# A change to a kernel

A Trainium2 kernel in raw Bass. Each change is traced through the code before it is run; then its result is given, and at the end why.

## The kernel

This version passes the check below. Parts that the changes do not touch are left out, as marked.

~~~python
from contextlib import ExitStack
import numpy as np
import concourse.bass as bass
from concourse import mybir
F32 = mybir.dt.float32
F32R = mybir.dt.float32r
I32 = mybir.dt.int32
ALU = mybir.AluOpType
ACT = mybir.ActivationFunctionType
P = 128
D = 256
KD = D // P
H = 4
# ... lines 14 to 24 left out
X1T_LAG, DOWN_LAG = 3, 6
WARM_UP = 8
FFN_LAG = 4
NATURAL = 2 * TS
FFN_PARTS = 6
PACKED = NATURAL + 1
CHUNKED = PACKED - 1
BLOCK = 32
def rope_tables():
# ... lines 34 to 44 left out
    for a in range(2):
        for e in range(2):
            rows = slice(a * DK + e * (DK // 2), a * DK + (e + 1) * (DK // 2))
# ... lines 48 to 52 left out
def build_block(nc, xT, x, w_proj, w_o, gn, w_ffn, rope, rope_by_row, out):
    tokens = x.shape[0]
    NT = tokens // P
    NSEQ = NT // TS
    LAST = NT + DOWN_LAG + 2
    with ExitStack() as ctx:
# ... lines 59 to 62 left out
        def sem(name):
            return ctx.enter_context(nc.semaphore(name))
        NF = KD * 2 * HID + HB * D
        NFP = FFN_PARTS
        LINE = 16
        wp_hi = sb("wp_hi", [P, 3, KD, 512], F32R)
        wp_lo = sb("wp_lo", [P, 3, KD, 512], F32R)
# ... lines 70 to 75 left out
        x1T_hi = sb("x1T_hi", [P, 2, KD, 2 * P], F32R)
        x1T_lo = sb("x1T_lo", [P, 2, KD, 2 * P], F32R)
        wo_raw = sb("wo_raw", [P, H, D])
        wf_int = sb("wf_int", [P, NF], I32)
# ... lines 80 to 87 left out
        xT_raw = sb("xT_raw", [P, 2, KD, 2 * P])
# ... lines 89 to 96 left out
        xT_hi = sb("xT_hi", [P, 2, KD, 2 * P], F32R)
        xT_lo = sb("xT_lo", [P, 2, KD, 2 * P], F32R)
# ... lines 99 to 114 left out
        wide_parts = sb("wide_parts", [P, 1])
        wide_flag = sb("wide_flag", [P, 1], I32)
        ms = sb("ms", [P, 2, H])
        ms_eps = sb("ms_eps", [P, 2, H])
        rms = sb("rms", [P, 2, H])
        st1 = sb("st1", [P, 6])
        mv1 = sb("mv1", [P, 2])
        ve1 = sb("ve1", [P, 1])
        rs1 = sb("rs1", [P, 1])
        st2 = sb("st2", [P, 2, 6])
        mv2 = sb("mv2", [P, 2, 2])
        ve2 = sb("ve2", [P, 2, 1])
        rs2 = sb("rs2", [P, 2, 1])
        wp_raw = wf_int[:, 0:3 * KD * 512].bitcast(F32).rearrange("p (c k n) -> p c k n", c=3, k=KD)
        z2 = wo_raw[:, 0:2, :]
        state = states[:, 0]
        act_g, h_full, x2, x1_late = (
# ... lines 132 to 137 stand in the diff
            shift = 3 * LINE if c * NF // NFP >= KD * 2 * HID else 0
            return slice(c * NF // NFP + shift, (c + 1) * NF // NFP + shift)
        def gate_up(w, k, kind, hb):
            at = (k * 2 + kind) * HID + hb * P
            return w[:, at:at + P]
        def down_w(w, hb):
            at = KD * 2 * HID + 3 * LINE + hb * D
            return w[:, at:at + D]
        b_rows = [bank("b_rows0"), bank("b_rows1")]
        b_turn = bank("b_turn")
        b_head = [bank("b_head0"), bank("b_head1")]
        b_state = bank("b_state")
        b_ffn = [bank("b_ffn0"), bank("b_ffn1")]
        wp_in = [sem(f"wp_in{c}") for c in range(3 * KD)]
        wo_in, gn_in = sem("wo_in"), sem("gn_in")
        wf_in = [sem(f"wf_in{c}") for c in range(NFP)]
        rope_in = [sem(f"rope_in{t}") for t in range(TS)]
        rope_q_in = [sem(f"rope_q_in{r}") for r in range(2)]
        xT_in = [sem(f"xT_in{r}") for r in range(2)]
        x_in = [sem(f"x_in{r}") for r in range(2)]
        ones_filled, consts, chunk_filled = sem("ones_filled"), sem("consts"), sem("chunk_filled")
        wp_high, wp_split = sem("wp_high"), sem("wp_split")
        wo_scaled, wo_high, wo_split = sem("wo_scaled"), sem("wo_high"), sem("wo_split")
        filled, wf_high, wf_split = sem("filled"), sem("wf_high"), sem("wf_split")
        low_squared, wide_summed, wide_known = sem("low_squared"), sem("wide_summed"), sem("wide_known")
        xT_high, xT_first, xT_split = sem("xT_high"), sem("xT_first"), sem("xT_split")
        qk_done, v_done, g_done = sem("qk_done"), sem("v_done"), sem("g_done")
        rot_parts, rotated = sem("rot_parts"), sem("rotated")
        k_parts, q_cosines = sem("k_parts"), sem("q_cosines")
        q_parts, q_rotated = sem("q_parts"), sem("q_rotated")
# ... lines 168 to 173 stand in the diff
        state_half, state_kept = sem("state_half"), sem("state_kept")
        update_done, mid_kept, next_kept, recalled = sem("update_done"), sem("mid_kept"), sem("next_kept"), sem("recalled")
        squared, ms_ready, rms_ready, y_ready = sem("squared"), sem("ms_ready"), sem("rms_ready"), sem("y_ready")
        yT_done, yT_high, yT_split = sem("yT_done"), sem("yT_high"), sem("yT_split")
        wo_done, z1_ready, z1_stats, z1_moments = sem("wo_done"), sem("z1_ready"), sem("z1_stats"), sem("z1_moments")
        z1_var, z1_rstd, x1_ready = sem("z1_var"), sem("z1_rstd"), sem("x1_ready")
        x1T_done, x1T_high, x1T_split = sem("x1T_done"), sem("x1T_high"), sem("x1T_split")
        ffn_done = [sem(f"ffn_done{j}") for j in range(3)]
        silu_done = [sem(f"silu_done{j}") for j in range(3)]
        h_ready = [sem(f"h_ready{j}") for j in range(3)]
        h_high = [sem(f"h_high{j}") for j in range(3)]
        h_split = [sem(f"h_split{j}") for j in range(3)]
        down_done, z2_ready, z2_stats, z2_moments = sem("down_done"), sem("z2_ready"), sem("z2_stats"), sem("z2_moments")
        z2_var, z2_rstd, x2_ready = sem("z2_var"), sem("z2_rstd"), sem("x2_ready")
        last_centred, last_half, last_stored = sem("last_centred"), sem("last_half"), sem("last_stored")
        last_var, last_rstd = sem("last_var"), sem("last_rstd")
        stored = [sem(f"stored{r}") for r in range(2)]
        def half(h):
            return slice((h % 2) * DK, (h % 2 + 1) * DK)
        def at(n, lag):
            s = n + lag
            return s, s // TS, s % TS
        def chunked(n):
            return CHUNKED <= n < NT - 1
# ... lines 198 to 201 left out
        def update_bank(s, t, j):
            return b_state[:, 0:2 * DV] if j == 0 else x1_bank(s, t)[:, 256:256 + 2 * DV]
# ... lines 204 to 212 left out
        def update_of(n, a):
            return b_state[:, 0:256] if a == 0 else x1_bank(*at(n, 1)[::2])[:, 256:512]
        def nexts_to(n):
            return 3 * ((n - CHUNKED) // TS) + min(n % TS + 1, TS - 1)
        def x1_of(n):
            return x1[:, n % 4, :] if n // 4 % 2 == 0 else x1_late[:, n % 4, :]
        def ffn_at(b, j):
            return LAST_FFN_BANKS.get((b, j), (3 * b + j) % 2)
        def ffn_before(b, j):
            if (b, j) in LAST_FFN_BANKS:
                same = [x for x, place in LAST_FFN_BANKS.items() if place == ffn_at(b, j)]
                i = same.index((b, j))
                if i > 0:
                    return same[i - 1]
                return (NT - 2, 1) if ffn_at(b, j) == (3 * (NT - 2) + 1) % 2 else (NT - 2, 2)
            return (b, 0) if j == 2 else (b - 1, j + 1)
        def moved(n):
            return PACKED <= n < NT - 1
        def moves(n):
# ... lines 232 to 237 stand in the diff
            return not isinstance(n, int) or lo <= n < NT
        def is_slot(s, n):
            return isinstance(s, int) and s == n
        def ffn_slot(s):
            return not isinstance(s, int) or FFN_LAG <= s < NT + FFN_LAG
        def states_to(q, t):
            return 3 * q + min(t + 1, TS - 1)
        def halves_to(n, q, t):
            return states_to(q, t) - (0 if is_slot(n, 0) else 1)
        def row_bank(t, k):
            return b_rows[(5 * t + k) % 2]
        def x2_of(n, r):
            return v_sb[:, r, 0:D] if isinstance(n, int) and n >= NT - 2 else x2[:, r, :]
        def without_down(s):
            return isinstance(s, int) and s <= DOWN_LAG
        def natural(s):
            return isinstance(s, int) and s < NATURAL
# ... lines 255 to 284 left out
        def x1_bank(s, t):
            return b_head[0] if isinstance(s, int) and s >= NT else b_ffn[(3 * t) % 2]
# ... lines 287 to 299 left out
        def _(sp):
            def load_xT(pair, ring):
                sp.dma_start(xT_raw[:, ring], xT[bass.ds(pair * P, P), :].rearrange("p (k n) -> p k n", k=KD)).then_inc(xT_in[ring], 16)
            def load_x(pair, ring):
                rows = x[bass.ds(pair * 2 * P, 2 * P), :].rearrange("(a p) d -> p a d", p=P)
                sp.dma_start(x_sb[:, 2 * ring:2 * ring + 2, :], rows).then_inc(x_in[ring], 16)
            def load_w_proj(c):
                for k in range(KD):
                    sp.dma_start(wp_raw[:, c, k], w_proj[c, k]).then_inc(wp_in[KD * c + k], 16)
# ... lines 309 to 312 left out
            sp.dma_start(rope_sb[:, 0], rope[0]).then_inc(rope_in[0], 16)
            sp.dma_start(rope_sb[:, 1], rope[1]).then_inc(rope_in[1], 16)
            load_xT(1, 1)
            sp.dma_start(wo_raw[:], w_o).then_inc(wo_in, 16)
            sp.dma_start(gn_sb[:], gn).then_inc(gn_in, 16)
            load_x(0, 0)
            sp.wait_ge(wp_split, 3 * KD)
            for c in range(NFP):
                if c == 1:
                    sp.wait_ge(xT_split, 2)
                    load_xT(2, 0)
                if c == 2:
                    sp.dma_start(rope_sb[:, 2], rope[2]).then_inc(rope_in[2], 16)
                sp.dma_start(wf_int[:, ffn_part(c)], w_ffn[c]).then_inc(wf_in[c], 16)
            sp.dma_start(rope_sb[:, 3], rope[3]).then_inc(rope_in[3], 16)
            load_x(1, 1)
            for r in range(2):
                sp.dma_start(rope_q[:, r], rope_by_row[r]).then_inc(rope_q_in[r], 16)
            def slot(s, q, t):
                ring = t // 2
                pair = 2 * q + t // 2 + 2
                if natural(s) and t % 2 == 1 and not is_slot(s, 1):
                    sp.wait_ge(xT_split, s + 1)
                    load_xT(pair, ring)
                if not natural(s) and t % 2 == 0 and (not isinstance(s, int) or 2 * pair < NT):
                    sp.wait_ge(xT_split, s + 2)
                    load_xT(pair, ring)
                m = s - 3
                if t % 2 == 0 and exists(m) and (not isinstance(s, int) or m + 4 < NT):
                    qm, tm = back(q, t, 3)
                    sp.wait_ge(z1_ready, m + 1)
                    load_x(2 * qm + tm // 2 + 2, tm // 2)
                n = s - DOWN_LAG - 2
                if exists(n):
                    tn = back(q, t, DOWN_LAG + 2)[1]
                    sp.wait_ge(x2_ready, n + 1)
                    if is_slot(n, NT - 1):
                        sp.dma_start(out[n * P:(n + 1) * P, 0:P], x2_of(n, tn % 2)[:, 0:P]).then_inc(stored[tn % 2], 16)
                    else:
                        sp.dma_start(out[bass.ds(n * P, P), :], x2_of(n, tn % 2)).then_inc(stored[tn % 2], 16)
            def move_k(n):
                blocks = k_blocks.rearrange("p (b j c) -> p b j c", b=2, c=BLOCK)
                sp.wait_ge(k_blocked, n - PACKED + 1)
                sp.wait_ge(scores_done, n)
                for i in range(P // BLOCK):
# ... lines 358 to 363 stand in the diff
                for r in range(2):
                    sp.wait_ge(stored[r], 16 * (NT // 2))
# ... lines 366 to 371 stand in the diff
        @block.tensor
        def _(pe):
            def wait_bank(s, k, stages):
                n, banks = len(stages), 2 if len(stages) == len(row_stages) else 1
                for d in range(banks, 6 * n, banks):
                    back_slots, stage = divmod(k - d, n)
                    lag, read = stages[stage]
                    m = s + back_slots - lag
                    if exists(m):
                        pe.wait_ge(read, m + 1)
                        return
            row_stages = [(0, v_copied), (DOWN_LAG + 1, z2_ready), (0, rot_parts), (0, g_gated), (2, z1_ready)]
            first_row_stages = [row_stages[2], row_stages[1], row_stages[0], *row_stages[3:]]
            turn_stages = [(2, yT_split), (0, qkT_kept)]
            def split_product(dst, stat, mov, begun=False, more=False, last_waits=None):
                n = len(stat)
                for i in range(n):
# ... lines 389 to 398 left out
            def projection_passes(dst, stat, mov, whole):
# ... lines 400 to 405 left out
                for c, cols in enumerate((slice(0, 256), slice(256, 512))):
# ... lines 407 to 421 left out
            def project(s, q, t, c, done):
                if not exists(s):
                    return
                ring, at = (t // 2) % 2, (t % 2) * P
                stat = [(xT_hi[:, ring, k, at:at + P], xT_lo[:, ring, k, at:at + P]) for k in range(KD)]
                mov = [(wp_hi[:, c, k, :], wp_lo[:, c, k, :]) for k in range(KD)]
                if is_slot(s, 0) and c == 0:
                    pe.wait_ge(xT_high, 1)
                elif c == (0 if natural(s) else 1):
# ... lines 431 to 433 left out
                elif without_down(s):
# ... lines 435 to 438 left out
                    elif c == 1:
# ... lines 440 to 442 left out
                elif s >= PACKED and c == 1:
# ... lines 444 to 446 left out
                elif s == PACKED:
                    pe.wait_ge(z2_ready, s - 6)
                elif s > PACKED:
                    pe.wait_ge(z1_ready, s - 2)
                elif natural(s):
# ... lines 452 to 455 left out
                if is_slot(s, 0):
                    for k in range(KD):
                        pe.wait_ge(wp_high, KD * c + k + 1)
# ... lines 459 to 462 left out
                        pe.wait_ge(wp_split, KD * c + k + 1)
                        mm = pe.matmul(dst[:], stat[k][0], mov[k][1], start=False, stop=k == KD - 1,
                                       skip_group_check=True)
                elif is_slot(s, 1) and c == 1:
# ... lines 467 to 469 left out
                elif is_slot(s, 1) or c == 2 and natural(s) and s <= FFN_LAG:
# ... lines 471 to 474 left out
            def query_block(dst, pair, block, last_waits=None):
                stat = [(wp_hi[:, 0, k, block * P:(block + 1) * P], wp_lo[:, 0, k, block * P:(block + 1) * P])
                        for k in range(KD)]
                mov = [(xT_hi[:, pair, k, :], xT_lo[:, pair, k, :]) for k in range(KD)]
                return split_product(dst[:, 0:256], stat, mov, last_waits=last_waits)
            def keys_and_queries(s, q, t, last_waits=None):
                if not exists(s):
                    return
                ring, at = (t // 2) % 2, (t % 2) * P
# ... lines 484 to 486 left out
                elif s == PACKED:
# ... lines 488 to 491 left out
                stat = [(xT_hi[:, ring, k, at:at + P], xT_lo[:, ring, k, at:at + P]) for k in range(KD)]
                mov = [(wp_hi[:, 0, k, 256:512], wp_lo[:, 0, k, 256:512]) for k in range(KD)]
# ... lines 494 to 501 left out
            def free_heads(s, q, t):
# ... lines 503 to 508 left out
                elif exists(n - 1) and not is_slot(n, 1):
# ... lines 510 to 515 left out
                elif exists(n - 2):
                    pe.wait_ge(state_kept, states_to(qn, tn) - 1)
                if tn < TS - 1:
# ... lines 519 to 521 left out
                    elif is_slot(s, 3):
                        pe.wait_ge(y_ready, 2)
            def recall_and_score(s, q, t):
                def q_of(n, tn, h):
                    if natural(n):
                        return qkT[half(h), h // 2]
                    return qT[half(h), tn // 2, h // 2, (tn % 2) * P:(tn % 2 + 1) * P]
                n, (qn, tn) = s - 1, back(q, t, 1)
                if exists(n):
                    if natural(s):
                        free_heads(s, q, t)
                    if tn > 0:
                        for h in range(H):
                            for i in range(2):
                                pe.matmul(o_of(n, h)[half(i)], q_of(n, tn, h)[:, half(i)], state[half(h), h // 2],
                                          start=h < 2, stop=False, skip_group_check=True)
                    for h in range(H):
                        for j in range(2):
                            mm = pe.matmul(scores_of(n, h)[half(j)], qkT[half(h), 2 + h // 2, half(j)],
                                           q_of(n, tn, h), start=(tn == 0 and h < 2), stop=True,
                                           skip_group_check=True)
# ... lines 543 to 549 stand in the diff
                        pe.wait_ge(masked, NT)
                        pe.wait_ge(x1T_split, n)
                    elif ffn_slot(s - 1):
                        pe.wait_ge(h_ready[1], s - FFN_LAG)
                        if s >= PACKED and t > 0:
                            pe.wait_ge(next_kept, nexts_to(s - 1))
                    else:
                        pe.wait_ge(y_ready, 2)
                    dst = x1_bank(s, t)
                    for k in range(KD):
                        mm = pe.transpose(dst[:, k * P:(k + 1) * P], x1_of(n)[:, k * P:(k + 1) * P], ident[:])
                    mm.then_inc(x1T_done, 1)
            def retain(s, q, t):
                n, (qn, tn) = s - 1, back(q, t, 1)
                if not exists(n):
                    return
                pe.wait_ge(masked, n + 1)
                pe.wait_ge(v_copied, n + 1)
# ... lines 568 to 607 left out
            def heads_ready(s):
# ... lines 609 to 616 left out
                if m >= CHUNKED:
                    pe.wait_ge(y_ready, m)
                    pe.wait_ge(mid_kept, m - CHUNKED + 1)
# ... lines 620 to 642 left out
            def heads(s):
                n, m = s - 1, s - 2
                if m >= CHUNKED:
                    recall(m)
                for h in range(H):
                    for a in range(2):
                        opened = m >= CHUNKED and (m % TS > 0 or (a + h) % 2 == 1)
# ... lines 650 to 660 left out
                if m >= CHUNKED:
                    pe.wait_ge(scores_done, n + 1)
                    retain_chunks(m)
            def last_recalls():
# ... lines 665 to 676 left out
                pe.wait_ge(next_kept, nexts_to(n - 1))
                recall_beside_scores(0).then_inc(recalled, 1)
                recall(n - 1)
                pe.wait_ge(recalled, 1)
                recall_beside_scores(1).then_inc(scores_done, 1)
                pe.wait_ge(scores_done, n + 1)
                retain_chunks(n - 1)
            def last_retain():
                n = NT - 1
                pe.wait_ge(masked, n + 1)
                for h in range(H):
                    mm = pe.matmul(o_of(n, h), attn[:, h, :], v_sb[:, n % 2, h * DV:(h + 1) * DV],
                                   start=False, stop=True, skip_group_check=True)
                mm.then_inc(o_done, 1)
            def gate_up_block(s, q, t, j, wide, last_waits=None):
                if not ffn_slot(s):
                    return
                f, ring = s - FFN_LAG, ((t - FFN_LAG) // 2) % 2
                hb, dst = 3 * (t % 2) + j, b_ffn[ffn_at(s, j)]
                if j == 0 or s >= NT - 1:
                    behind = 2 if s < NT - 1 or t % 2 == 0 or s == NT - 1 and dst is x1_bank(s, t) else 3
                    pe.wait_ge(x1T_split, s - behind)
# ... lines 699 to 704 stand in the diff
                mov = [(x1T_hi[:, ring, k, :], x1T_lo[:, ring, k, :]) for k in range(KD)]
                for kind in range(2):
                    stat = [(gate_up(wf_hi, k, kind, hb), gate_up(wf_lo, k, kind, hb) if wide else None)
                            for k in range(KD)]
                    mm = split_product(dst[:, kind * 256:(kind + 1) * 256], stat, mov,
                                       last_waits=last_waits if kind == 1 else None)
                mm.then_inc(ffn_done[j], 1)
            def attention_out(s, q, t, free=None, last_waits=None):
                n = s - 2
                if exists(n):
                    pe.wait_ge(yT_split, n + 1)
                    if is_slot(s, 2):
                        pe.wait_ge(wo_split, 1)
                    if without_down(s):
                        pe.wait_ge(rot_parts, s + 1)
                    elif free:
                        pe.wait_ge(*free)
                    elif n + 3 > PACKED:
# ... lines 723 to 728 left out
            def down(s, q, t, wide, parts=(0, 1, 2), free=None, begun=False, more=False):
# ... lines 730 to 732 left out
                ring, at = ((t - DOWN_LAG) // 2) % 2, (t % 2) * P
# ... lines 734 to 738 left out
                for i, j in enumerate(parts):
                    pe.wait_ge(h_split[j], s - FFN_LAG if t % 2 == 0 else s - FFN_LAG - 1)
                    stat = [(h_hi[:, ring, hb, at:at + P], h_lo[:, ring, hb, at:at + P]) for hb in (j, 3 + j)]
# ... lines 742 to 745 left out
            def sum_wide():
                pe.wait_ge(low_squared, NFP)
                pe.wait_ge(x1T_split, 1)
# ... lines 749 to 757 left out
            def to_projections(s, q, t, wide):
# ... lines 759 to 763 left out
                elif not natural(s) and not gate_first(s, t):
# ... lines 765 to 812 left out
            def drain(wide):
# ... lines 814 to 826 left out
                turn_x1(*at(NT - 3, X1T_LAG))
# ... lines 828 to 837 left out
                turn_x1(*at(NT - 2, X1T_LAG))
                gate_up_block(*at(NT + 1, 0), 1, wide)
                gate_up_block(*at(NT + 1, 0), 2, wide)
                turn_x1(*at(NT - 1, X1T_LAG))
# ... lines 842 to 885 left out
        def _(act):
            def split_xT(s, q, t):
                ring, at = t // 2, (t % 2) * P
                act.wait_ge(xT_in[ring], 16 * (q + 1))
                if exists(s - 4):
                    act.wait_ge(g_done, s - 3)
                act.copy(xT_hi[:, ring, :, at:at + P], xT_raw[:, ring, :, at:at + P]).then_inc(xT_high, 1)
            def keep_qk(s, q, t):
                n = s - 1
                if exists(n) and not moved(n):
# ... lines 896 to 899 left out
                    act.copy(qkT[:, first:4], b_turn[:, first * P:512].rearrange("p (b n) -> p b n", n=P)).then_inc(
                        qkT_kept, 1)
            def turn_quarters(dst, src, a):
                low, high = slice(a * DK, a * DK + DK // 2), slice(a * DK + DK // 2, (a + 1) * DK)
                act.copy(dst[low], src[high, 0:256])
                return act.copy(dst[high], src[low, 0:256])
# ... lines 906 to 913 left out
                        last.then_inc(rot_parts, 1)
            def copy_first_q():
                act.wait_ge(q_first_done, 1)
                act.copy(q_first[:], b_turn[:, 0:256]).then_inc(q_first_copied, 1)
            def turn_first_q():
                act.wait_ge(q_first_copied, 1)
                turn_quarters(q_first_turn, q_first, 0)
                turn_quarters(q_first_turn, q_first, 1).then_inc(q_first_turned, 1)
            def copy_v(s, q, t):
                if exists(s):
                    act.wait_ge(v_done, s + 1)
                    if exists(s - 2):
                        act.wait_ge(o_done, s - 1)
                        if s < PACKED:
                            act.wait_ge(state_done, states_to(*back(q, t, 2)))
                    act.copy(v_sb[:, t % 2], v_bank(s, t)[:]).then_inc(v_copied, 1)
            def split_x1T(s, q, t):
# ... lines 931 to 941 stand in the diff
                    if exists(s - 4):
                        act.wait_ge(y_ready, s - 3)
                    if not chunked(s):
                        act.activation(g_sb[:, t], g_bank(s, t)[:], ACT.Silu).then_inc(g_gated, 1)
                        return
                    by_head = lambda ap: ap.rearrange("p (c a n) -> p a c n", a=2, n=DV)
                    src, dst = by_head(g_bank(s, t)[:]), by_head(g_sb[:, t])
                    act.activation(dst[:, 0], src[:, 0], ACT.Silu)
                    for a in range(2):
                        last = act.activation(dst[half(1 - a), 1], src[half(a), 1], ACT.Silu)
                    last.then_inc(g_gated, 1)
            def split_y(s, q, t):
                n = s - 2
                if exists(n):
                    act.wait_ge(yT_done, n + 1)
                    if exists(n - 1):
                        act.wait_ge(wo_done, n)
                    act.copy(yT_hi[:], b_turn[:]).then_inc(yT_high, 1)
# ... lines 960 to 979 left out
            def split_h(s, t, j):
# ... lines 981 to 986 left out
                act.copy(h_hi[:, ((t - FFN_LAG) // 2) % 2, hb], h_full[:, u]).then_inc(h_high[j], 1)
            def split_ffn(c):
                act.wait_ge(wf_in[c], 16)
                act.copy(wf_hi[:, ffn_kept(c)], wf_int[:, ffn_part(c)]).then_inc(wf_high, 1)
            def sum_low_ffn(c):
                act.wait_ge(wf_split, c + 1)
                act.activation(wf_int[:, ffn_part(c)].bitcast(F32), wf_lo[:, ffn_kept(c)].bitcast(F32), ACT.Square,
# ... lines 994 to 996 left out
            def split_w_proj(c, k):
                act.wait_ge(wp_in[KD * c + k], 16)
                act.copy(wp_hi[:, c, k], wp_raw[:, c, k]).then_inc(wp_high, 1)
# ... lines 1000 to 1003 left out
            for c in (1, 2):
                for k in range(KD):
                    split_w_proj(c, k)
            def steady_slot(s, q, t):
# ... lines 1008 to 1011 left out
                gate(s - 1, t - 1, 1)
                split_h(s - 1, t - 1, 0)
                split_h(s - 1, t - 1, 1)
                split_xT(s + 2, *back(q, t, -2))
                gate(s - 1, t - 1, 2)
                split_xT(s + 3, *back(q, t, -3))
                copy_first_q()
                turn_q(s, q, t, 0)
                split_x1T(s, q, t)
                split_y(s, q, t)
                turn_q(s, q, t, 1)
                split_h(s - 1, t - 1, 2)
                gate_v(s, q, t)
                gate(s, t, 0)
                turn_first_q()
            def packed_slot(s):
                q, t = s // TS, s % TS
                b, tb = s - 1, (s - 1) % TS
# ... lines 1030 to 1036 stand in the diff
                keep_qk(s, q, t)
                if s > PACKED:
                    gate(b, tb, 0)
                gate(b, tb, 1)
                if s > PACKED:
# ... lines 1042 to 1047 stand in the diff
                split_h(b, tb, 2)
                if s > PACKED:
                    mean_squares(*at(s - 2, 1))
                copy_v(s, q, t)
            def early_slot(s, q, t):
                prev = (s - 1, *back(q, t, 1))
                if s == 0:
                    copy_v(s, q, t)
                    gate_v(s, q, t)
                    split_xT(s + 2, *back(q, t, -2))
                    act.wait_ge(consts, 1)
                    act.copy(causal_chunk[half(0)], causal[half(0), 0:CHUNK])
                    act.copy(causal_chunk[half(1)], causal[half(1), CHUNK:P]).then_inc(chunk_filled, 1)
                    return
                keep_qk(s, q, t)
                if s == 4:
                    sum_low_ffn(2)
                split_xT(s + 2, *back(q, t, -2))
# ... lines 1066 to 1070 left out
                split_x1T(s, q, t)
# ... lines 1072 to 1084 left out
            def first_ffn_slot(s, q, t):
# ... lines 1086 to 1093 left out
                split_x1T(s, q, t)
# ... lines 1095 to 1098 left out
            def slot(s, q, t, ahead):
# ... lines 1100 to 1117 left out
                split_x1T(s, q, t)
# ... lines 1119 to 1122 left out
            def drain():
                gate_v(*at(NT - 1, 0))
                keep_qk(*at(NT - 1, 1))
                split_x1T(*at(NT - 4, X1T_LAG))
# ... lines 1127 to 1135 left out
                split_x1T(*at(NT - 3, X1T_LAG))
# ... lines 1137 to 1145 left out
                split_x1T(*at(NT - 2, X1T_LAG))
# ... lines 1147 to 1149 left out
                split_x1T(*at(NT - 1, X1T_LAG))
# ... lines 1151 to 1177 left out
        def _(dve):
            def split_w_proj(c, k):
                dve.wait_ge(wp_high, KD * c + k + 1)
# ... lines 1181 to 1184 left out
            def split_ffn(c):
                part, kept = ffn_part(c), ffn_kept(c)
                dve.wait_ge(wf_high, c + 1)
                dve.tensor_tensor(wf_lo[:, kept], wf_int[:, part], wf_hi[:, kept].bitcast(F32),
# ... lines 1189 to 1214 left out
            def rotate_sin(s, q, t):
                if exists(s):
                    src, sin = halves(qk_bank(s, t)[:]), rope_sb[:, t, 1]
                    for e in range(2):
                        last = dve.tensor_tensor(halves(rot_s[:])[:, :, e], src[:, :, 1 - e], sin, ALU.mult)
# ... lines 1220 to 1232 left out
            def rotate_k(s, q, t):
                if exists(s):
# ... lines 1235 to 1238 left out
                    src, cos, sin = halves(qk_bank(s, t)[:, 256:512]), rope_sb[:, t, 0, H:2 * H], rope_sb[:, t, 1, H:2 * H]
                    dve.tensor_tensor(halves(rot_c[:, 256:512]), src,
                                      cos.unsqueeze(2).broadcast_to((P, H, 2, DK // 2)), ALU.mult)
                    for e in range(2):
                        last = dve.tensor_tensor(halves(rot_s[:, 256:512])[:, :, e], src[:, :, 1 - e], sin, ALU.mult)
# ... lines 1244 to 1252 left out
            def sum_k(s, q, t):
                if exists(s):
# ... lines 1255 to 1260 left out
                    if s - 2 >= CHUNKED:
                        dve.wait_ge(update_done, s - 1 - CHUNKED)
# ... lines 1263 to 1301 left out
            def packed_rotate_k(s, q, t):
                dve.wait_ge(qk_done, s + 1)
                dve.wait_ge(rotated, s)
                src, cos, sin = halves(qk_bank(s, t)[:, 256:512]), rope_sb[:, t, 0, H:2 * H], rope_sb[:, t, 1, H:2 * H]
                dve.tensor_tensor(halves(rot_c[:, 256:512]), src,
                                  cos.unsqueeze(2).broadcast_to((P, H, 2, DK // 2)), ALU.mult)
                for e in range(2):
                    last = dve.tensor_tensor(halves(rot_s[:, 256:512])[:, :, e], src[:, :, 1 - e], sin, ALU.mult)
# ... lines 1310 to 1321 left out
                    dve.tensor_tensor(qT[:, pair, block], rot_c[:, 0:256], rot_s[:, 0:256], ALU.add).then_inc(
                        q_rotated, 1)
            def hidden(s, t, j):
                if not ffn_slot(s):
                    return
                u, f = ffn_at(s, j), s - FFN_LAG
                dve.wait_ge(silu_done[j], f + 1)
                if j == 0 and s < PACKED:
                    dve.wait_ge(z1_stats, s - 1)
                bb, jb = ffn_before(s, j)
                if ffn_slot(bb):
                    dve.wait_ge(h_split[jb], bb - FFN_LAG + 1)
                dve.tensor_tensor(h_full[:, u], b_ffn[u][:, 256:512], act_g[:, u], ALU.mult).then_inc(h_ready[j], 1)
            def norm_1(s, q, t):
                n, tn = s - X1T_LAG, back(q, t, X1T_LAG)[1]
                if exists(n):
                    dve.wait_ge(z1_rstd, n + 1)
                    if n == 4:
# ... lines 1340 to 1348 stand in the diff
                if exists(n):
                    dve.wait_ge(z2_rstd, n + 1)
                    if is_slot(n, NT - 2):
                        dve.wait_ge(o_done, NT)
                    elif exists(n - 2):
                        dve.wait_ge(stored[r], 16 * (2 * qn + tn // 2))
                    dve.tensor_scalar(x2_of(n, r), z2[:, r, :], mv2[:, r, 0:1], rs2[:, r, 0:1], ALU.subtract,
                                      ALU.mult).then_inc(x2_ready, 1)
            def mask(s, q, t):
                n = s - 1
                if exists(n):
                    dve.wait_ge(scores_done, n + 1)
                    if is_slot(s, 1):
                        dve.wait_ge(consts, 1)
                    if exists(n - 1):
                        dve.wait_ge(o_done, n)
                    by_half = attn[:].rearrange("p (c a) n -> p a c n", a=2)
                    if n >= CHUNKED:
                        dve.wait_ge(squared, 4 * n)
                    if chunked(n):
                        if n == CHUNKED:
                            dve.wait_ge(chunk_filled, 1)
                        for a in range(2):
                            last = dve.tensor_tensor(by_half[:, a, :, 0:CHUNK],
                                                     b_head[a][:, 0:2 * CHUNK].rearrange("p (c n) -> p c n", c=2),
                                                     causal_chunk[:].unsqueeze(1).broadcast_to((P, 2, CHUNK)), ALU.mult)
                        last.then_inc(masked, 1)
                        return
                    for a in range(2):
                        last = dve.tensor_tensor(by_half[:, a], head_bank(n, a)[:, 0:256].rearrange("p (c n) -> p c n", c=2),
                                                 causal[:].unsqueeze(1).broadcast_to((P, 2, P)), ALU.mult)
                    last.then_inc(masked, 1)
            def split_x1T(s, q, t):
                n = s - X1T_LAG
# ... lines 1383 to 1390 stand in the diff
                if exists(n):
                    dve.wait_ge(yT_high, n + 1)
                    dve.tensor_tensor(yT_lo[:], b_turn[:], yT_hi[:].bitcast(F32), ALU.subtract).then_inc(yT_split, 1)
            def add_lower(s, q, t):
                n, (qn, tn) = s - 1, back(q, t, 1)
                if exists(n) and not is_slot(n, 1) and tn < TS - 1:
                    flat = state[:].rearrange("p c n -> p (c n)")
                    dve.wait_ge(state_done, states_to(qn, tn))
                    if tn == 0:
                        dve.tensor_copy(flat, update_bank(s, t, 1)).then_inc(state_half, 1)
                    else:
                        dve.tensor_tensor(flat, update_bank(s, t, 1), flat, ALU.add).then_inc(state_half, 1)
            def add_upper(s, q, t):
                n, (qn, tn) = s - 1, back(q, t, 1)
                if exists(n) and tn < TS - 1:
                    flat = state[:].rearrange("p c n -> p (c n)")
                    if is_slot(n, 1):
# ... lines 1408 to 1411 left out
            def add_first_half(n):
                old, new = (x.rearrange("p c n -> p (c n)") for x in (states[:, n % 2], state_mid[:]))
                dve.wait_ge(update_done, n - CHUNKED + 1)
# ... lines 1415 to 1419 left out
            def add_second_half(n):
                if n % TS < TS - 1:
                    old, new = (x.rearrange("p c n -> p (c n)") for x in (state_mid[:], states[:, (n + 1) % 2]))
                    dve.wait_ge(mid_kept, n - CHUNKED + 1)
                    dve.tensor_tensor(new, update_of(n, 1), old, ALU.add).then_inc(next_kept, 1)
            def gated_output(s, q, t):
                n, tn = s - 1, back(q, t, 1)[1]
                if exists(n):
# ... lines 1428 to 1431 left out
                    for h in range(H):
                        cols = slice(h * DV, (h + 1) * DV)
# ... lines 1434 to 1436 left out
            def residual_1(s, q, t):
                n, (qn, tn) = s - 2, back(q, t, 2)
                if exists(n):
                    dve.wait_ge(wo_done, n + 1)
                    dve.wait_ge(x_in[tn // 2], 16 * (qn + 1))
                    if exists(n - 1):
                        dve.wait_ge(x1_ready, n)
# ... lines 1444 to 1451 left out
            def residual_2(s, q, t):
                n, tn = s - DOWN_LAG, back(q, t, DOWN_LAG)[1]
                if exists(n):
# ... lines 1455 to 1457 left out
                    dve.scalar_tensor_tensor(z2[:, tn % 2], down_bank(s, t)[:, 0:D], SCALE * SCALE, x1_of(n),
# ... lines 1459 to 1476 left out
            for c in range(3):
                for k in range(KD):
                    split_w_proj(c, k)
            def steady_slot(s, q, t):
# ... lines 1481 to 1484 left out
                hidden(s - 1, t - 1, 1)
                residual_2(*prev)
                stats_2(*prev)
                hidden(s - 1, t - 1, 2)
                rotate_k(s, q, t)
                rotate_q(s, q, t)
                moments_2(s - DOWN_LAG - 1, back(q, t, DOWN_LAG + 1)[1], waited=has_q(s, t))
                mask(s, q, t)
                split_x1T(s, q, t)
                add_lower(s, q, t)
                split_y(s, q, t)
                sum_k(s, q, t)
                add_upper(s, q, t)
                finish_q(s, q, t)
                residual_1(s, q, t)
                hidden(s, t, 0)
                moments_1(s - 2, waited=True)
# ... lines 1502 to 1508 stand in the diff
                    finish_first_q()
                else:
                    gated_output(*at(s - 3, 1))
                residual_2(*at(s - 7, DOWN_LAG))
                if s > PACKED:
                    hidden(b, tb, 0)
                hidden(b, tb, 1)
                if s > PACKED:
# ... lines 1517 to 1522 stand in the diff
                if s > PACKED:
                    residual_1(*at(s - 3, 2))
                    moments_1(s - 3)
                add_first_half(s - 1)
# ... lines 1527 to 1532 stand in the diff
                add_q(s, q, t)
                mask(*at(s - 1, 1))
            def early_slot(s, q, t):
                prev = (s - 1, *back(q, t, 1))
                if s < 3:
                    norm_1(s, q, t)
                    rotate_cos(s, q, t)
                    rotate_sin(s, q, t)
                    gated_output(*prev)
                else:
                    gated_output(*prev)
                    norm_1(s, q, t)
                    rotate_cos(s, q, t)
                    rotate_sin(s, q, t)
                if s < 3:
                    rotate(s, q, t)
                mask(s, q, t)
                split_x1T(s, q, t)
# ... lines 1551 to 1567 left out
            def first_ffn_slot(s, q, t):
# ... lines 1569 to 1578 left out
                split_x1T(s, q, t)
# ... lines 1580 to 1586 left out
            def slot(s, q, t):
# ... lines 1588 to 1609 left out
                split_x1T(s, q, t)
# ... lines 1611 to 1616 left out
            def drain():
                norm_2(*at(NT - 8, DOWN_LAG + 1))
                gated_output(*at(NT - 3, 1))
                split_x1T(*at(NT - 4, X1T_LAG))
# ... lines 1621 to 1628 left out
                norm_1(*at(NT - 3, X1T_LAG))
# ... lines 1630 to 1632 left out
                split_x1T(*at(NT - 3, X1T_LAG))
# ... lines 1634 to 1645 left out
                norm_1(*at(NT - 2, X1T_LAG))
# ... lines 1647 to 1650 left out
                split_x1T(*at(NT - 2, X1T_LAG))
                norm_1(*at(NT - 1, X1T_LAG))
                hidden(NT + 1, 1, 1)
                hidden(NT + 1, 1, 2)
                split_x1T(*at(NT - 1, X1T_LAG))
# ... lines 1656 to 1686 left out
        def _(pool):
# ... lines 1688 to 1697 left out
            def split_xT(s, q, t):
                ring, at = t // 2, (t % 2) * P
# ... lines 1700 to 1702 left out
                pool.tensor_tensor(xT_lo[:, ring, :, at:at + P], xT_raw[:, ring, :, at:at + P],
                                   xT_hi[:, ring, :, at:at + P].bitcast(F32), ALU.subtract).then_inc(
                                       xT_split, 2 if is_slot(s, 1) else 1)
            def split_h(s, t, j):
# ... lines 1707 to 1709 left out
                ring = ((t - FFN_LAG) // 2) % 2
                pool.wait_ge(h_high[j], s - FFN_LAG + 1)
                pool.tensor_tensor(h_lo[:, ring, hb], h_full[:, u], h_hi[:, ring, hb].bitcast(F32),
# ... lines 1713 to 1749 left out
            def packed_slot(s):
# ... lines 1751 to 1754 left out
                elif exists(s + 2):
# ... lines 1756 to 1817 left out
def kernel(L0_attn_x, L0_attn_Wq, L0_attn_Wk, L0_attn_Wv, L0_attn_Wg, L0_attn_Wo, L0_attn_gn_weight,
# ... lines 1819 to 1827 left out
    ffn = np.concatenate([rows(gate_up).reshape(P, KD * 2 * HID),
                          rows(np.asarray(L0_ffn_w_down).T).reshape(P, HB * D)], 1)
    rope, rope_by_row = rope_tables()
    arrays = {
        "in_xT": laid(x.reshape(-1, 2 * P, KD, P).transpose(0, 3, 2, 1)).reshape(-1, KD * 2 * P),
        "in_x": x,
        "in_w_proj": laid(proj.reshape(KD, P, 3, 512).transpose(2, 0, 1, 3)),
# ... lines 1835 to 1847 left out
~~~

## The check

Each version is built for the chip and then run in the instruction-level simulator with its race detector on. The run must end, and the outputs must be finite and agree with the reference within bounds. A version can fail by a data race, a semaphore race, a deadlock, NaN or inf, wrong values, a read of memory that it has not written, or a refusal by the build. The simulator fills memory that was never written with NaN and refuses most reads of bytes that still belong to an earlier tile.

## Change 1, to the kernel above

~~~diff
--- before.py
+++ after.py
@@ -132,6 +132,8 @@
             wf_int[:, c * 512:(c + n) * 512].bitcast(F32).rearrange("p (r n) -> p r n", r=rings)
             for c, n, rings in ((0, 1, 2), (1, 1, 2), (2, 1, 2), (3, 2, 4)))
         k_blocks = wf_int[:, 5 * 512:5 * 512 + 256].bitcast(F32)
+        x1_blocks = wf_int[:, 5 * 512 + 256:6 * 512].bitcast(F32)
+        x1T_raw = wf_int[:, 6 * 512:6 * 512 + 256].bitcast(F32).rearrange("p (k n) -> p k n", k=KD)
         def ffn_part(c):
             return slice(c * NF // NFP, (c + 1) * NF // NFP)
         def ffn_kept(c):
@@ -168,6 +170,7 @@
         q_first_done, q_first_copied, q_first_turned = sem("q_first_done"), sem("q_first_copied"), sem("q_first_turned")
         qkT_done, qkT_kept = sem("qkT_done"), sem("qkT_kept")
         k_blocked, k_moved = sem("k_blocked"), sem("k_moved")
+        x1_blocked, x1_moved = sem("x1_blocked"), sem("x1_moved")
         v_copied, g_gated = sem("v_copied"), sem("g_gated")
         scores_done, masked = sem("scores_done"), sem("masked")
         o_done, state_done = sem("o_done"), sem("state_done")
@@ -232,6 +235,12 @@
             return 16 * (P // BLOCK) ** 2 * (n - PACKED + 1)
         def turned_before(n):
             return min(n, PACKED)
+        def moved_x1(n):
+            return n % 2 == 0 and CHUNKED <= n < NT - 5
+        def x1_moves(n):
+            return 16 * (P // BLOCK) ** 2 * ((n - CHUNKED) // 2 + 1)
+        def x1_turns(n):
+            return sum(not moved_x1(i) for i in range(n))
         def packed_rows(s, k):
             return b_rows[(5 * s + k) % 2]
         def exists(n, lo=0):
@@ -358,6 +367,14 @@
                     src = slice(i * BLOCK, (i + 1) * BLOCK)
                     for j in range(P // BLOCK):
                         sp.dma_start(qkT[j * BLOCK:(j + 1) * BLOCK, 2:4, src], blocks[src, :, j, :]).then_inc(k_moved, 16)
+            def move_x1(n):
+                blocks = x1_blocks.rearrange("p (k j c) -> p k j c", k=KD, c=BLOCK)
+                sp.wait_ge(x1_blocked, (n - CHUNKED) // 2 + 1)
+                sp.wait_ge(x1T_split, n - 1)
+                for i in range(P // BLOCK):
+                    src = slice(i * BLOCK, (i + 1) * BLOCK)
+                    for j in range(P // BLOCK):
+                        sp.dma_start(x1T_raw[j * BLOCK:(j + 1) * BLOCK, :, src], blocks[src, :, j, :]).then_inc(x1_moved, 16)
             def drain():
                 for s in range(NT, LAST):
                     slot(s, s // TS, s % TS)
@@ -366,6 +383,8 @@
                 sp.wait_ge(last_stored, 16)
             for s in range(NT):
                 slot(s, s // TS, s % TS)
+                if s >= PACKED and moved_x1(s - 3):
+                    move_x1(s - 3)
                 if moved(s):
                     move_k(s)
             drain()
@@ -543,7 +562,7 @@
                     mm.then_inc(scores_done, 1)
             def turn_x1(s, q, t):
                 n, tn = s - X1T_LAG, back(q, t, X1T_LAG)[1]
-                if exists(n):
+                if exists(n) and not moved_x1(n):
                     pe.wait_ge(x1_ready, n + 1)
                     if isinstance(s, int) and s >= NT:
                         pe.wait_ge(y_ready, NT - 1)
@@ -699,6 +718,8 @@
                 if s < PACKED:
                     if j == 0 and t > 0:
                         pe.wait_ge(state_half, halves_to(s - 1, q, t - 1))
+                elif j == 0 and s < NT and t > 0:
+                    pe.wait_ge(next_kept, nexts_to(s - 1))
                 bb, jb = ffn_before(s, j)
                 if ffn_slot(bb):
                     pe.wait_ge(h_ready[jb], bb - FFN_LAG + 1)
@@ -931,11 +952,14 @@
                 n = s - X1T_LAG
                 if exists(n):
                     ring, at = ((t - 3) // 2) % 2, ((t - 3) % 2) * P
-                    act.wait_ge(x1T_done, n + 1)
+                    if moved_x1(n):
+                        act.wait_ge(x1_moved, x1_moves(n))
+                    else:
+                        act.wait_ge(x1T_done, x1_turns(n) + 1)
                     if exists(n - 4):
                         act.wait_ge(ffn_done[2], n - 2 if (t - 3) % 2 == 0 else n - 3)
-                    act.copy(x1T_hi[:, ring, :, at:at + P],
-                             x1_bank(s, t)[:, 0:KD * P].rearrange("p (k n) -> p k n", k=KD)).then_inc(x1T_high, 1)
+                    src = x1T_raw if moved_x1(n) else x1_bank(s, t)[:, 0:KD * P].rearrange("p (k n) -> p k n", k=KD)
+                    act.copy(x1T_hi[:, ring, :, at:at + P], src).then_inc(x1T_high, 1)
             def gate_v(s, q, t):
                 if exists(s):
                     act.wait_ge(g_done, s + 1)
@@ -1030,7 +1054,8 @@
                 if s == PACKED:
                     mean_squares(*at(s - 2, 1))
                 else:
-                    split_x1T(*at(s - 4, X1T_LAG))
+                    if not moved_x1(s - 4):
+                        split_x1T(*at(s - 4, X1T_LAG))
                     gate_v(*at(s, -1))
                 if exists(s + 3):
                     split_xT(*at(s, 3))
@@ -1042,6 +1067,8 @@
                     split_y(*at(s - 3, 2))
                 split_h(b, tb, 0)
                 split_h(b, tb, 1)
+                if moved_x1(s - 4):
+                    split_x1T(*at(s - 4, X1T_LAG))
                 gate(b, tb, 2)
                 turn_q(s, q, t, 0)
                 turn_q(s, q, t, 1)
@@ -1340,9 +1367,15 @@
                         dve.wait_ge(low_squared, NFP - 2)
                     if exists(n - 8):
                         dve.wait_ge(z2_ready, n - 7)
-                        dve.wait_ge(x1T_done, n - 7)
+                        if not moved_x1(n - 8):
+                            dve.wait_ge(x1T_done, x1_turns(n - 8) + 1)
                     dve.tensor_scalar(x1_of(n), z1[:], mv1[:, 0:1], rs1[:, 0:1], ALU.subtract,
                                       ALU.mult).then_inc(x1_ready, 1)
+            def block_x1(n):
+                if n > CHUNKED:
+                    dve.wait_ge(x1_moved, x1_moves(n - 2))
+                dve.wait_ge(x1_ready, n + 1)
+                dve.transpose(x1_blocks, x1_of(n)).then_inc(x1_blocked, 1)
             def norm_2(s, q, t):
                 n, (qn, tn) = s - DOWN_LAG - 1, back(q, t, DOWN_LAG + 1)
                 r = tn % 2
@@ -1383,8 +1416,8 @@
                 if exists(n):
                     ring, at = ((t - 3) // 2) % 2, ((t - 3) % 2) * P
                     dve.wait_ge(x1T_high, n + 1)
-                    dve.tensor_tensor(x1T_lo[:, ring, :, at:at + P],
-                                      x1_bank(s, t)[:, 0:KD * P].rearrange("p (k n) -> p k n", k=KD),
+                    src = x1T_raw if moved_x1(n) else x1_bank(s, t)[:, 0:KD * P].rearrange("p (k n) -> p k n", k=KD)
+                    dve.tensor_tensor(x1T_lo[:, ring, :, at:at + P], src,
                                       x1T_hi[:, ring, :, at:at + P].bitcast(F32), ALU.subtract).then_inc(x1T_split, 1)
             def split_y(s, q, t):
                 n = s - 2
@@ -1502,7 +1535,7 @@
             def packed_slot(s):
                 q, t = s // TS, s % TS
                 b, tb = s - 1, (s - 1) % TS
-                if s > PACKED:
+                if s > PACKED and not moved_x1(s - 4):
                     split_x1T(*at(s - 4, X1T_LAG))
                 norm_2(*at(s - 8, DOWN_LAG + 1))
                 if s == PACKED:
@@ -1517,6 +1550,8 @@
                     split_y(*at(s - 3, 2))
                 packed_rotate_k(s, q, t)
                 packed_rotate_q(s, q, t)
+                if moved_x1(s - 4):
+                    split_x1T(*at(s - 4, X1T_LAG))
                 stats_2(*at(s - 7, DOWN_LAG))
                 hidden(b, tb, 2)
                 moments_2(s - 7, (s - 7) % TS)
@@ -1527,6 +1562,8 @@
                 turned_sines(s, q, t)
                 add_second_half(s - 1)
                 norm_1(*at(s - 3, X1T_LAG))
+                if moved_x1(s - 3):
+                    block_x1(s - 3)
                 sum_k(s, q, t)
                 if moved(s):
                     block_k(s)
~~~

### Trace

**Step 1. The hunks in order.**
- Aliases: `x1_blocks` (`wf_int` columns 2816 to 3071) and `x1T_raw` (3072 to 3327).
- Two semaphores, `x1_blocked` and `x1_moved`.
- Helpers `moved_x1`, `x1_moves`, `x1_turns`.
- SP: `move_x1`, 16 DMAs per moved tile, and its call in the slot loop ahead of `move_k`.
- PE `turn_x1`: skipped for a moved tile.
- PE `gate_up_block`: a `next_kept` wait for j == 0 at s >= PACKED.
- ACT `split_x1T`: waits on `x1_moved` or a renumbered `x1T_done`, with a new source.
- ACT `packed_slot`: the moved tile's split goes after `split_h(b, tb, 1)`.
- DVE `norm_1`: renumbered `x1T_done` wait; new `block_x1`.
- DVE `split_x1T`: new source.
- DVE `packed_slot`: the moved tile's split goes after `packed_rotate_q`; `block_x1(s - 3)` follows `norm_1`.

**Step 2. Constants.** Four rope loads give TS = 4, so NATURAL = 8, PACKED = 9, CHUNKED = 8. `moved_x1` takes even n from 8 while n < NT - 5. With NT = 16 these are tiles 8 and 10. The value of NT is not printed; any multiple of four from 16 up moves tile 8. In every case a moved tile n belongs to slot s = n + 3, which is odd.

**Step 3. Is the block arithmetic right?** The transpose of 32x32 blocks puts x1[32i+c, 128k+32j+r] at partition 32i+r, column 128k+32j+c. The DMA takes `blocks[src, :, j, :]` to partitions 32j+r, columns (k, 32i+c). That is x1 transposed, as PE would give it. Both sides are SBUF float32 with 32 partitions in dim 0 and shape [32, 2, 32]. The Trainium skill, in "VectorE: DVE Perf Modes", says that the Vector transpose works in 32x32 blocks, which is what this uses. The layout holds.

**Step 4. Does anything else still own the new columns?** HB = 6 hidden blocks give NF = 4608, and each `ffn_part` is 768 wide. `x1_blocks` lies in part 3 and `x1T_raw` in part 4. ACT's Square writes those parts. `norm_1` waits `low_squared, NFP - 2` at n == 4, which suits part 3. For part 4, PE's `sum_wide` waits `low_squared, NFP`; DVE's later waits on PE results carry that order to `x1_blocked`, on which SP waits. The call position of `sum_wide` is left out, so this is closed only as far as its lines show.

**Step 5. Buffer reuse and the DMA counts.** For n = 8 the target is 16*16*1 = 256; for n = 10 it is 512. `block_x1(10)` waits for 256 first, so the DMAs of tile 10, issued only after `x1_blocked` reaches 2, cannot fill the earlier count. Every wait uses the full total, as "DMA: Bandwidth & Descriptors" in the Trainium skill requires. `x1T_raw` is rewritten for n = 10 after `x1T_split >= 9`, and DVE increments that only after `x1T_high` of tile 8. Both readers are then finished.

**Step 6. The renumbered PE count.** `x1_turns(8)` = 8, so tile 7 waits for 8 and tile 9 for `x1_turns(9) + 1` = 9: tiles 0 to 7 plus tile 9 are nine turns. The numbering agrees.

**Step 7. The waits that left with `turn_x1`.** It waited `h_ready[1], s - FFN_LAG` and `next_kept, nexts_to(s - 1)`. At s = 11, `gate_up_block` with j == 0 uses bank (3*11) % 2 = 1, and `x1_bank` with t = 3 is (9) % 2 = 1, the same bank. `ffn_before(11, 0)` is (10, 1), giving `h_ready[1] >= 7`, and 11 - 4 = 7. The new line gives `next_kept >= nexts_to(10)` = 3. Bank protection survives the removal.

**Step 8. What does gate_up of slot 11 wait for?** The unchanged lines are `if j == 0 or s >= NT - 1:` then `behind = 2 if s < NT - 1 ...` and `pe.wait_ge(x1T_split, s - behind)`. At s = 11, j = 0, the wait is `x1T_split >= 9`. The only printed increment is one per tile in DVE's `split_x1T`, so 9 means tiles 0 to 8 are split. Tile 8 is a moved tile. The data used at odd t are the older pair, tiles 6 and 7, yet the wait still names tile 8; no hunk lowers it.

**Step 9. Where does DVE split tile 8 now?** The split of tile s - 4 = 8 is in `packed_slot(12)`. Formerly it was the first instruction there. Now `if s > PACKED and not moved_x1(s - 4)` skips it, and the sequence with b = 11 is: `norm_2`, `gated_output`, `residual_2`, `hidden(11, 3, 0)`, `hidden(11, 3, 1)`, later `packed_rotate_k`, `packed_rotate_q`, and only then `split_x1T` for tile 8.

**Step 10. Can `hidden(11, 3, 0)` pass?** f = 7, so it waits `silu_done[0] >= 8`. The eighth silu for j = 0 is ACT's `gate` for slot 11, whose input is the eighth `ffn_done[0]`, since `gate_up_block` increments once per slot from s = 4. ACT's `gate` body is left out, but it cannot produce that silu without that block. The eighth `ffn_done[0]` comes from PE's `gate_up_block` at s = 11, which waits `x1T_split >= 9`. That comes from DVE's instruction behind `hidden(11, 3, 0)` in the same queue. The cycle is closed:
- DVE `hidden(11, 3, 0)` waits for ACT's silu.
- ACT waits for PE's block.
- PE waits for DVE's split of tile 8.

**Step 11. Could another path break it?** ACT is no help: its split of tile 8 now follows `gate(b, tb, 0)`, `gate(b, tb, 1)`, `split_h(b, tb, 0)` and `split_h(b, tb, 1)` with b = 11, so `x1T_high` 9 stands behind the same silu and behind `h_ready`. `split_x1T` for tile 8 has no other call in slot 11, where s - 4 = 7. DMA timing plays no part, since all orders here are program order on one queue plus waits.

**Step 12. The remaining places.** SP's `move_x1(8)` in slot 11 gets `x1_blocked` from DVE slot 11, ahead of `block_k(11)`, so SP itself is not crossed. `norm_1` skips the `x1T_done` wait for reused moved tiles; `z2_ready, n - 7` follows the residual use, and the block read of x1 is on DVE itself. No certain fault arises there before slot 12.

**Step 13. Weighing.** The cycle of steps 8 to 10 holds on every schedule once tile 8 is moved. The possible weak point of step 4 is ordered as far as it is visible and shows no earlier failure. The forecast is that the engines stop at DVE slot 12, with PE stuck on `x1T_split >= 9`: a deadlock. The one reservation is the unprinted NT.

Verdict before the run: it deadlocks (chance of passing: 5 in 100).

### Result

The version deadlocked.

~~~text
DeadlockException: Deadlock detected!
simulate(): machine quiescent with 12 timeline(s) still parked — deadlock:
  Core 0: DVE waits for ACT, ACT waits for PE, PE waits for DVE.
  The program has branches, so an instruction said to be still to come may never run.
  Core 0: DVE is stuck at I-12477 (EventSemaphore, just before kernel.py:1361): silu_done0 (Sem191) is 7 and must be >= 8. ACT I-10749 (Activation, kernel.py:1003) would add 1, but comes 1 instruction after I-10748, where ACT is stuck; 24 more instructions would add to it.
  Core 0: ACT is stuck at I-10748 (EventSemaphore, just before kernel.py:1003): ffn_done0 (Sem188) is 7 and must be >= 8. PE I-2130 (Matmult, kernel.py:414) would add 1, but comes 8 instructions after I-2122, where PE is stuck; 56 more instructions would add to it.
  Core 0: PE is stuck at I-2122 (EventSemaphore, just before kernel.py:414
~~~

## Trying a fix

Steps 8 to 10 found this cycle: `silu_done0` 7 of 8 is DVE at `hidden(11, 3, 0)`, `ffn_done0` 7 of 8 is ACT's gate; PE's line is cut. For a moved tile the bank holds no turn, so `behind` must be 3, naming only tiles 0 to 7.

~~~diff
--- before.py
+++ after.py
@@ -714,5 +714,5 @@
                 hb, dst = 3 * (t % 2) + j, b_ffn[ffn_at(s, j)]
                 if j == 0 or s >= NT - 1:
-                    behind = 2 if s < NT - 1 or t % 2 == 0 or s == NT - 1 and dst is x1_bank(s, t) else 3
+                    behind = 3 if moved_x1(s - 3) else 2 if s < NT - 1 or t % 2 == 0 or s == NT - 1 and dst is x1_bank(s, t) else 3
                     pe.wait_ge(x1T_split, s - behind)
                 if s < PACKED:
~~~

At slot 11 the wait becomes `x1T_split >= 8`, already met in slot 10, and the block reads tiles 6 and 7. The bank is still guarded by `h_ready[1]` and `next_kept`. Slot 13 gets the same cure. The stronger wait also ordered PE behind the rest of DVE's slot 11, such as `mask`; a left-out matmul may have leaned on that. Such a hidden race, or the visibility gap of step 4, is the main risk. Chance of passing: 77 in 100.

The patched version passed the check.

The pass confirms that the threshold of 9 closed the ring and that `s - 3` suffices where tile `s - 3` is moved; the patched version was not run on a chip. The patch cures the fault and gives up no part of the change. The forecast's fear of a left-out matmul that leaned on the stronger wait was a guess, and no race was reported. The change's added `next_kept` line was not tested alone.

## Why change 1 failed

A wait must not depend on an increment that is queued behind the wait's own consequence; the rule comes from the code. Before the change tile 8 was turned into `b_ffn[1]`, so the wait for its split guarded that bank, and the split opened DVE's slot 12, ahead of the `hidden` call. A chip should hang too (not run), since the ring is made of queue order and waits alone; the Trainium skill's "Debugging Trainium Hangs" names unsatisfiable waits as a cause.

The trace in hindsight. The forecast of the trace was right. Steps 8 to 10 decided it and hold. Step 4 rested on the left-out call position of `sum_wide`, and step 10 on the left-out body of `gate`; the result confirms ACT's wait on `ffn_done0`. Step 2 left NT open: 7 + 1 + 24 increments of `silu_done0`, at one per slot, make 32 likely. The patched version's pass shows that the doubt of step 4 raised no failure in the simulator.

To carry over. When an increment moves later in its queue, as the split of tile 8 did here, recheck every wait on its counter: whether the threshold still counts that increment, whether the waiter still needs it, and whether the increment now stands behind work which that wait feeds.
